# A change to a kernel

A Trainium2 kernel in raw Bass. Each change is traced through the code before it is run; then its result is given, and at the end why.

## The inputs

The reference program's inputs, by name, type and shape:

~~~text
x: float32 [4, 512, 512]
ctx_2048: float32 [4, 512, 512]
mask_BxS2_bk0: bool [4, 512]
L0_attn_q_w: float32 [512, 512]
L0_attn_q_b: float32 [512]
L0_attn_kv_w: float32 [1024, 512]
L0_attn_kv_b: float32 [1024]
L0_attn_o_w: float32 [512, 512]
L0_xattn_gamma: float32 []
L0_ffn_w_gate: float32 [2048, 512]
L0_ffn_w_up: float32 [2048, 512]
L0_ffn_w_down: float32 [512, 2048]
L1_attn_Wqkv: float32 [512, 1536]
L1_attn_bqkv: float32 [1536]
L1_attn_Wo: float32 [512, 512]
L1_attn_bo: float32 [512]
L1_ffn_gate_up_packed: int32 [2816, 64]
L1_ffn_gate_up_scales: float16 [4, 2816]
L1_ffn_down_packed: int32 [512, 176]
L1_ffn_down_scales: float16 [11, 512]
~~~

## The kernel

This version passes the check below. Parts that the changes do not touch are left out, as marked.

~~~python
from contextlib import ExitStack
import concourse.bass as bass
import numpy as np
from concourse import mybir
F32 = mybir.dt.float32
F32R = mybir.dt.float32r
BF16 = mybir.dt.bfloat16
F16 = mybir.dt.float16
I32 = mybir.dt.int32
U32 = mybir.dt.uint32
U8 = mybir.dt.uint8
U16 = mybir.dt.uint16
# ... lines 13 to 15 left out
P = 128
B, S, D = 4, 512, 512
NT = S // P
NF = D // P
# ... lines 20 to 23 left out
class Memory:
    def __init__(self, nc, tiles, names, stage):
        self.nc, self.tiles, self.names, self.stage, self.sems = nc, tiles, names, stage, []
    def sbuf(self, name, shape, dt=F32, side="left"):
        return self.tiles.enter_context(self.nc.sbuf_tensor(f"{self.stage}_{name}", shape, dt, side=side))
    def sem(self, name):
        self.sems.append(self.names.enter_context(self.nc.semaphore(f"{self.stage}_{name}")))
        return self.sems[-1]
class Past:
    def __init__(self, norm, names, sems):
# ... lines 34 to 41 stand in the diff
    def __init__(self, nc, ctx, n):
        self.stats = ctx.enter_context(nc.sbuf_tensor(f"norm{n}_stats", [P, NT, 6], F32))
        self.mean_var = ctx.enter_context(nc.sbuf_tensor(f"norm{n}_mean_var", [P, NT, 2], F32))
        self.var = ctx.enter_context(nc.sbuf_tensor(f"norm{n}_var_eps", [P, NT], F32))
        self.rstd = ctx.enter_context(nc.sbuf_tensor(f"norm{n}_rstd", [P, NT], F32))
        self.power = ctx.enter_context(nc.sbuf_tensor(f"norm{n}_power", [P, NT], F32))
def transpose_tiles(pe, bank, source, ident, tiles=4):
# ... lines 49 to 51 left out
def split_matmuls(pe, bank, lhs, rhs, tiles, before=None):
# ... lines 53 to 58 left out
def wait_apart(eng, past, *waits):
    eng.wait_ge(past, 1)
    for sem, value in waits:
        eng.wait_ge(sem, value)
def there(b, t):
    return 0 <= b * NT + t < B * NT
def wait_tile(eng, sem, b, t, per=1, k=None):
# ... lines 66 to 75 left out
class Norm:
    def __init__(self, m, X, tiles):
        self.X, self.stats, self.mean_var = X, tiles.stats, tiles.mean_var
        self.var, self.rstd, self.power = tiles.var, tiles.rstd, tiles.power
        self.power_set, self.summed, self.measured, self.averaged, self.var_ready, self.rstd_ready, self.normed = (
            m.sem(n) for n in ("power_set", "summed", "measured", "averaged", "var_ready", "rstd_ready", "normed"))
    def constants(self, dve):
        dve.memset(self.power[:], -0.5).then_inc(self.power_set, 1)
    def statistics(self, dve, b, t):
        wait_apart(dve, self.power_set, (self.summed, b * NT + t + 1))
        dve.bn_stats(self.stats[:, t, :], self.X[:, b, t, :]).then_inc(self.measured, 1)
        wait_apart(dve, self.power_set, (self.measured, b * NT + t + 1))
        dve.bn_aggr(self.mean_var[:, t, :], self.stats[:, t, :]).then_inc(self.averaged, 1)
    def variance(self, dve, b):
        dve.wait_ge(self.averaged, (b + 1) * NT)
        dve.tensor_scalar(self.var[:], self.mean_var[:, :, 1], LN_EPS, None, ALU.add).then_inc(self.var_ready, 1)
    def scale(self, dve, b, tiles=range(NT)):
        for t in tiles:
            dve.wait_ge(self.rstd_ready, b + 1)
            dve.tensor_scalar(self.X[:, b, t, :], self.X[:, b, t, :], self.mean_var[:, t, 0:1], self.rstd[:, t:t + 1],
                              ALU.subtract, ALU.mult).then_inc(self.normed, 1)
    def root(self, pool, b):
        pool.wait_ge(self.var_ready, b + 1)
        pool.tensor_tensor(self.rstd[:], self.var[:], self.power[:], ALU.pow).then_inc(self.rstd_ready, 1)
class TileNorm:
    def __init__(self, m, X, tiles):
        self.X, self.stats, self.mean_var = X, tiles.stats, tiles.mean_var
        self.var, self.rstd, self.power = tiles.var, tiles.rstd, tiles.power
        self.power_set, self.summed, self.measured, self.averaged, self.var_ready, self.rstd_ready, self.normed = (
            m.sem(n) for n in ("power_set", "summed", "measured", "averaged", "var_ready", "rstd_ready", "normed"))
# ... lines 106 to 109 left out
    def statistics(self, dve, b, t):
        if not there(b, t):
            return
        i = t % NT
        wait_apart(dve, self.power_set, (self.summed, b * NT + t + 1))
        dve.bn_stats(self.stats[:, i, :], self.tile(b, t)).then_inc(self.measured, 1)
        wait_apart(dve, self.power_set, (self.measured, b * NT + t + 1))
        dve.bn_aggr(self.mean_var[:, i, :], self.stats[:, i, :]).then_inc(self.averaged, 1)
        wait_tile(dve, self.averaged, b, t)
        dve.tensor_scalar(self.var[:, i:i + 1], self.mean_var[:, i, 1:2], LN_EPS, None,
                          ALU.add).then_inc(self.var_ready, 1)
    def root(self, pool, b, t):
        if not there(b, t):
            return
        i = t % NT
        wait_tile(pool, self.var_ready, b, t)
        pool.tensor_tensor(self.rstd[:, i:i + 1], self.var[:, i:i + 1], self.power[:, 0:1], ALU.pow).then_inc(self.rstd_ready, 1)
    def scale(self, dve, b, t):
        if not there(b, t):
            return
        i = t % NT
        wait_tile(dve, self.rstd_ready, b, t)
        dve.tensor_scalar(self.tile(b, t), self.tile(b, t), self.mean_var[:, i, 0:1], self.rstd[:, i:i + 1],
# ... lines 133 to 143 stand in the diff
        v_column = m.sbuf("v_column", [P, NF])
# ... lines 145 to 151 stand in the diff
        qkT = m.sbuf("qkT", [P, 2, NQ, S], F32R)
        v = m.sbuf("v", [P, 2, NT, D], F32R)
        probs = m.sbuf("probs", [P, NT, S])
        pT = m.sbuf("pT", [P, 2, NT, S], F32R)
# ... lines 156 to 158 left out
        norm = Norm(m, X, norm_tiles)
# ... lines 160 to 171 left out
        place = {group: n for n, group in enumerate(order)}
# ... lines 173 to 182 left out
        qk_ready, qk_rotated, qk_summed, qk_high, qk_low = (
            m.sem(n) for n in ("qk_ready", "qk_rotated", "qk_summed", "qk_high", "qk_low"))
        v_ready, v_biased, v_high, v_low = (m.sem(n) for n in ("v_ready", "v_biased", "v_high", "v_low"))
        scores_ready, neg_ready, probs_ready, p_turned, p_high, p_low = (
            m.sem(n) for n in ("scores_ready", "neg_ready", "probs_ready", "p_turned", "p_high", "p_low"))
# ... lines 188 to 195 left out
        def _(sp):
            for f in range(NF):
                sp.dma_start(x_raw[0][:, f], rows(xT_in[0])[:, f]).then_inc(xt_loaded[f], 16)
# ... lines 199 to 201 left out
            for c in range(NF):
                sp.dma_start(columns(w_raw[1], c), columns(rows(qk_wT[1]), c)).then_inc(k_loaded[c], 16)
            sp.dma_start(v_raw, rows(v_w)).then_inc(v_loaded, 16)
            sp.dma_start(o_raw, rows(o_wT)).then_inc(o_loaded, 16)
            def x_in_place(b):
                sp.dma_start(X[:, b], rows(x_in[b])).then_inc(x_loaded[b], 16)
            sp.wait_ge(w_low, NQ)
            for f in range(NF):
                sp.dma_start(xt[:, f], rows(xT_in[1])[:, f]).then_inc(xt_loaded[f], 16)
# ... lines 211 to 214 left out
            x_in_place(1)
            x_in_place(2)
            for b in range(2, B):
# ... lines 218 to 223 stand in the diff
                pool.wait_ge(qk_rotated, b * NQ + o + 1)
                if b * NQ + o >= 2:
                    pool.wait_ge(qk_high, b * NQ + o - 1)
                    pool.wait_ge(qk_low, b * NQ + o - 1)
# ... lines 228 to 230 left out
            def low(b, o):
                pool.wait_ge(qk_high, b * NQ + o + 1)
                pool.tensor_tensor(qkT[:, 1, o], qk[:, o % 2], qkT[:, 0, o].bitcast(F32), ALU.subtract).then_inc(qk_low, 1)
            for b in range(B):
                for o in range(NQ):
                    add(b, o)
                    if o >= 1:
                        low(b, o - 1)
# ... lines 239 to 245 stand in the diff
                act.dma_start(columns(w_raw[0], c), columns(rows(qk_wT[0]), c)).then_inc(q_loaded[c], 16)
            def x_highs(b):
                for f in range(NF):
# ... lines 249 to 251 left out
                    act.activation(xT[:, 0, f], x_raw[b][:, f], ACT.Copy).then_inc(x_high, 1)
# ... lines 253 to 256 left out
            def qk_highs(b, o):
                act.wait_ge(qk_summed, b * NQ + o + 1)
                if b and o == 0:
                    act.wait_ge(scores_ready, b * NT)
# ... lines 261 to 296 left out
        def _(dve):
# ... lines 298 to 307 left out
            def rotate(b, o):
# ... lines 309 to 314 left out
                for half in range(2):
                    to = slice(64 * half, 64 * half + 64)
                    at = slice(64 - 64 * half, 128 - 64 * half)
# ... lines 318 to 327 left out
            for b in range(B):
# ... lines 329 to 351 left out
                for t in range(NT):
                    dve.wait_ge(scores_ready, b * NT + t + 1)
# ... lines 354 to 366 left out
                dve.wait_ge(inverted, b + 1)
                dve.wait_ge(x_loaded[b], 16)
                for t in range(NT):
# ... lines 370 to 379 stand in the diff
                n = place[group]
                if n >= 4:
                    pe.wait_ge(*freed(*order[n - 4]))
                return bank(*group)[:]
            def project(b, o):
                w, c = divmod(o, NF)
# ... lines 386 to 389 left out
                split_matmuls(pe, take("qk", b, o), lambda a, k: wT[:, a, k, w, c * P:(c + 1) * P],
                              lambda a, k: xT[:, a, k], NF).then_inc(qk_ready, 1)
            def turn(b, t):
# ... lines 393 to 395 left out
                transpose_tiles(pe, banks[t], probs[:, t].rearrange("p (s n) -> p s n", s=NT), ident).then_inc(p_turned, 1)
# ... lines 397 to 400 left out
            for e in range(NF):
                to = take("fold", 0, e)
# ... lines 403 to 406 left out
            to = take("bias", 0, 0)
# ... lines 408 to 411 left out
            for b in range(B):
# ... lines 413 to 419 left out
                for t in range(NT):
                    split_matmuls(pe, take("scores", b, t), lambda a, k: qkT[:, a, k, t * P:(t + 1) * P],
                                  lambda a, k: qkT[:, a, NF + k], NF).then_inc(scores_ready, 1)
# ... lines 423 to 435 left out
        return Past(norm, names, m.sems)
class TernaryWeights:
    FF = 4 * D
    CHUNK = FF
# ... lines 440 to 452 stand in the diff
        raw = [self.raw[n // 4][:, n % 4] for n in range(8)]
        self.chunks = raw + [raw[n] for n in (2, 3, 6, 7)]
        halves = [raw[n].bitcast(BF16)[:, h * self.CHUNK:(h + 1) * self.CHUNK] for n in (0, 1, 4, 5) for h in range(2)]
        self.homes = [self.first[:]] + halves[:7]
    def load(self, sp, n, sources):
        w, c = divmod(n, 4)
        columns = rows(sources[w])[:, :, c * D:(c + 1) * D] if w < 2 else rows(sources[w])[:, 4 * c:4 * c + 4]
        sp.dma_start(self.chunks[n].rearrange("p (k n) -> p k n", k=4), columns).then_inc(self.loaded[n], 16)
    def sum(self, act, n, half, junk=None):
        w, c = divmod(n, 4)
        junk = self.first[:].bitcast(F32) if junk is None else junk
        act.wait_ge(self.loaded[n], 16)
        act.wait_ge(self.summed, 2 * n + half)
        act.activation(junk, self.chunks[n][:, half * 1024:half * 1024 + 1024], ACT.Abs,
                       accum_out=self.sums[:, w, 2 * c + half:2 * c + half + 1]).then_inc(self.summed, 1)
    def total(self, dve, of, n):
        dve.wait_ge(self.summed, 8 * of.stop)
        dve.tensor_reduce(self.sums2[:, of], self.sums[:, of], AX, ALU.add).then_inc(self.totals, 1)
    def means(self, dve, of, bank, n):
        dve.wait_ge(self.spread, n)
        dve.tensor_scalar(self.mean[:, of], bank, 1.0 / float(self.FF * D), self.EPS, ALU.mult, ALU.max).then_inc(self.measured, 1)
        dve.wait_ge(self.measured, n)
        dve.reciprocal(self.rate[:, of], self.mean[:, of]).then_inc(self.rated, 1)
    def shift(self, dve, n):
        dve.wait_ge(self.rated, n // 8 + 1)
        dve.tensor_scalar(self.chunks[n], self.chunks[n], self.rate[:, n // 4:n // 4 + 1], ROUND, ALU.mult,
# ... lines 479 to 481 left out
        dve.tensor_scalar(self.chunks[n], self.chunks[n], ROUND + 1, ROUND - 1, ALU.min, ALU.max).then_inc(self.clipped, 1)
    def keep(self, act, n, home=None):
# ... lines 484 to 508 stand in the diff
        neg = m.sbuf("neg", [P, 2, TILES])
        total = m.sbuf("total", [P, 2, TILES])
        inverse = m.sbuf("inverse", [P, 2, TILES])
        spread = m.sbuf("spread", [P, 2, D])
        part = m.sbuf("part", [P, 2, D])
# ... lines 514 to 522 stand in the diff
        inverted, o_ready, spread_ready, spread_kept, scaled = (
            m.sem(n) for n in ("inverted", "o_ready", "spread_ready", "spread_kept", "scaled"))
        def kept(n):
            g, k = divmod(n, TILES)
# ... lines 527 to 530 left out
        def turned_tile(n):
            g, k = divmod(n, TILES)
            h, q = divmod(k, NF)
            return (pT[:, g % 2, h, :, q * P:(q + 1) * P], banks[3 + n % 2][:].rearrange("p (l q) -> p l q", l=NF))
        @block.sync
        def _(sp):
            past.over(sp)
            sp.dma_start(gamma[:], gamma_in.to_broadcast([P, 1])).then_inc(gamma_loaded, 16)
# ... lines 539 to 551 stand in the diff
                    sp.dma_start(cT[:, b % 2], rows(ctxT_in[b])).then_inc(cT_loaded[b % 2], 16)
                if FIRST_LOAD <= g < FIRST_LOAD + 8:
                    weights.load(sp, g - FIRST_LOAD, w_ternary)
            for n in (8, 9):
                sp.wait_ge(weights.kept, n - 5)
                weights.load(sp, n, w_ternary)
        @block.gpsimd
        def _(pool):
            past.over(pool)
# ... lines 561 to 593 stand in the diff
        @block.scalar
        def _(act):
            past.over(act)
            for n in range(ALL + TILES + 1):
                g, k = divmod(n, TILES)
# ... lines 599 to 605 left out
                if 0 <= t < ALL and t % TILES in BY_ACT:
# ... lines 607 to 609 left out
                    to, source = turned_tile(t)
                    act.activation(to, source, ACT.Copy).then_inc(kept_by_act, 1)
# ... lines 612 to 617 left out
                if k in (3, 5) and FIRST_SUM <= g < FIRST_SUM + 8:
                    weights.sum(act, g - FIRST_SUM, (3, 5).index(k))
                if (g, k) in KEEP_AT:
                    weights.keep(act, KEEP_AT.index((g, k)))
        @block.vector
        def _(dve):
            past.over(dve)
            norm.constants(dve)
            dve.wait_ge(gamma_loaded, 16)
# ... lines 627 to 632 stand in the diff
                t = n - LAG
                if 0 <= t < ALL and t % TILES not in BY_ACT:
                    dve.wait_ge(p_turned, t + 1)
                    if t // TILES >= 2:
                        dve.wait_ge(o_ready, t // TILES - 1)
                    to, source = turned_tile(t)
                    dve.tensor_copy(to, source).then_inc(kept_by_dve, 1)
                if k == 2 and 1 <= g <= PAIRS:
# ... lines 641 to 645 left out
                if k == 1 and 2 <= g <= PAIRS + 1:
# ... lines 647 to 651 left out
                    dve.tensor_tensor(part[:, j % 2], banks[5 + j % 2][:], spread[:, j % 2], ALU.mult).then_inc(scaled, 1)
                if k == 3 and 2 <= g <= PAIRS + 1:
                    norm.statistics(dve, 0, g - 2)
                if k == 4 and 3 <= g <= PAIRS + 2:
                    norm.scale(dve, 0, g - 3)
                if g == MEANS - 1 and k == 6:
                    weights.total(dve, slice(0, 2), 1)
                if g == MEANS and k == 5:
                    weights.means(dve, slice(0, 2), banks[7][:, 0:2], 1)
                if (g, k) in SHIFT_AT:
                    weights.shift(dve, SHIFT_AT.index((g, k)))
                if (g, k) in CLIP_AT:
# ... lines 664 to 676 stand in the diff
                        last = pe.matmul(banks[n % 3][:], xS[:, g % 2, h, q * P:(q + 1) * P], part_of_c[:, g % 2, h],
                                         start=c == 0, stop=c == 1)
                    last.then_inc(scores_ready, 1)
                if g == MEANS and k == 3:
# ... lines 681 to 683 left out
                    pe.matmul(banks[7][:, 0:2], weights.ones[:], weights.sums2[:, 0:2], start=True,
                              stop=True).then_inc(weights.spread, 1)
                t = n - LAG
                if 0 <= t < ALL:
# ... lines 688 to 693 stand in the diff
                    j, f0 = g - 1, k - 4
                    b, pair = divmod(j, NT)
                    if f0 == 0:
# ... lines 697 to 701 left out
                    for f in (f0, f0 + 1):
                        for hh in range(NH):
                            at = slice(DH * hh, DH * hh + DH)
                            last = pe.matmul(banks[5 + j % 2][at, :], cT[:, b % 2, f, pair * P + DH * hh:pair * P + DH * hh + DH],
                                             pT[:, j % 2, hh, f], start=f == 0, stop=f == NF - 1)
                    if f0 == 2:
                        last.then_inc(o_ready, 1)
                        pe.wait_ge(gamma_ready, 1)
# ... lines 710 to 714 left out
                        for qq in range(NF):
                            for hh in range(NH):
                                at = slice(DH * hh, DH * hh + DH)
# ... lines 718 to 721 left out
def ternary_ffn(nc, block, names, past, w_ternary, weights, hadamard, X, norm_tiles, banks, ident):
    FF = 4 * D
    NA = FF // P
    CH = FF // D
    TILES = B * NT
# ... lines 727 to 729 left out
    with ExitStack() as ctx:
# ... lines 731 to 739 left out
        rate = m.sbuf("rate", [P, NT])
# ... lines 741 to 753 left out
        norm = TileNorm(m, X, norm_tiles)
# ... lines 755 to 781 left out
        place = {use: n for n, use in enumerate(order)}
# ... lines 783 to 807 left out
        def _(act):
            past.over(act)
            SUM_AT = ((0, 2), (0, 3), (1, 0), (1, 1), (1, 2), (1, 3), (2, 0), (2, 1))
            def silus(t, c):
# ... lines 812 to 819 left out
                if (t, c) in SUM_AT:
                    n, half = divmod(SUM_AT.index((t, c)), 2)
# ... lines 822 to 967 left out
        def _(pe):
# ... lines 969 to 988 left out
            def step(t):
                gate_up(t, 0)
                gate_up(t, 1)
                if tile(t - 3):
                    pe.wait_ge(yq_ready, t - 2)
                    for g in range(2):
                        to = take("yT", t - 3, g).bitcast(BF16)
# ... lines 996 to 998 left out
                if tile(t - 2):
                    pe.wait_ge(butterfly, 3 * (t - 1))
                    for g in range(CH):
                        to = take("zT", t - 2, g)
# ... lines 1003 to 1010 left out
                if tile(t - 2):
                    for c in range(CH):
                        pe.wait_ge(zT_ready, CH * (t - 2) + c + 1)
                        to = take("y", t - 2, c)
# ... lines 1015 to 1018 left out
                if tile(t + 1):
                    n = t + 1
                    pe.wait_ge(q_ready, n + 1)
                    to = take("qT", n, 0).bitcast(BF16)
# ... lines 1023 to 1041 left out
def causal_attention(nc, block, names, past, gpsimd_copies, wqkv, qk_bias, v_bias, wo, bo_row, later, own_head, X, norm_tiles, banks, ident):
    DH, GH = 32, 4
    GROUPS = B * NF
    STEPS = 11
    SCALE = DH ** -0.5
    MASKED = -10000.0
    TILE = (3, 3, 3, 3, 2, 2, 2, 2, 1, 1, 0)
    FIRST = (0, 1, 2, 3, 0, 1, 2, 3, 0, 2, 0)
    HEADS = (1, 1, 1, 1, 1, 1, 1, 1, 2, 2, 4)
# ... lines 1051 to 1054 left out
    BY_ACT = (1, 3, 4, 5, 7, 8, 9)
# ... lines 1056 to 1064 left out
    with ExitStack() as ctx:
# ... lines 1066 to 1075 left out
        xT = m.sbuf("xT", [P, 2, NF, S], F32R)
# ... lines 1077 to 1093 left out
        norm = Norm(m, X, norm_tiles)
# ... lines 1095 to 1107 left out
        qk_ready, qk_high, qk_low, v_ready, v_kept, sums_ready, tails_kept = (
            m.sem(n) for n in ("qk_ready", "qk_high", "qk_low", "v_ready", "v_kept", "sums_ready", "tails_kept"))
        q_stacked, k_stacked = ([m.sem(f"{x}_stacked_by_sync"), by_gpsimd] for x, by_gpsimd in zip("qk", gpsimd_copies))
        scores_ready, masked, tops_ready, neg_ready, probs_ready, p_turned, kept_by_act, kept_by_dve = (
            m.sem(n) for n in ("scores_ready", "masked", "tops_ready", "neg_ready", "probs_ready", "p_turned",
                               "kept_by_act", "kept_by_dve"))
# ... lines 1114 to 1121 left out
        def raw(n):
            at = (pT[:].rearrange("p r h t -> p (r h t)"), oT[:].rearrange("p f s -> p (f s)"),
# ... lines 1124 to 1134 left out
        def unit_kept(n):
            G, u = divmod(n, NU)
            first = sum(one in BY_ACT for one in range(u))
# ... lines 1138 to 1140 left out
        def tile(n):
            G, k = divmod(n, STEPS)
            i, h, heads = TILE[k], FIRST[k], HEADS[k]
# ... lines 1144 to 1146 left out
        def stack(eng, G, j, by):
            to, stacked = ((qS, q_stacked), (kS, k_stacked))[j]
            eng.wait_ge(qk_low, 2 * G + j + 1)
            if G >= 2 and j == 0:
                eng.wait_ge(scores_ready, (G - 1) * STEPS)
            for c, part in enumerate(PARTS[j]):
                for h in (2 * by, 2 * by + 1):
                    eng.dma_start(to[DH * c:DH * c + DH, G % 2, h].bitcast(F32),
                                  qk[DH * h:DH * h + DH, j, part].bitcast(F32)).then_inc(stacked[by], 16)
        @block.sync
        def _(sp):
            past.over(sp)
            sp.dma_start(bias[:], qk_bias).then_inc(bias_loaded, 16)
            for n, (w, c) in enumerate(pieces):
                if n == 4:
                    stack(sp, 0, 0, 0)
                    stack(sp, 0, 1, 0)
                sp.dma_start(raw(n), piece(rows(wqkv), w, c)).then_inc(w_loaded[n], 16)
            sp.dma_start(w_o[:], rows(wo)).then_inc(wo_loaded, 16)
            for to, source in ((v_column[:], v_bias), (bo, bo_row.to_broadcast([P, D])),
                               (step_in[:], later[:, :, 0:LATER]), (own, own_head[0:LATER])):
                sp.dma_start(to, source).then_inc(consts, 16)
# ... lines 1169 to 1174 stand in the diff
            pool.memset(lowest[:], MASKED).then_inc(masks, 1)
            for i in range(NT):
                pool.memset(count[:, i * GH:(i + 1) * GH], float(P * (NT - 1 - i))).then_inc(masks, 1)
# ... lines 1178 to 1182 left out
            pool.wait_ge(masks, 4 + NT)
            pool.tensor_copy(mask[:], wT[:, 0:P]).then_inc(masks, 1)
            stack(pool, 0, 0, 1)
# ... lines 1186 to 1193 stand in the diff
                    stack(pool, G, 0, 1)
                    stack(pool, G, 1, 1)
                if g == 2:
# ... lines 1197 to 1200 left out
            norm.root(pool, B - 1)
        @block.scalar
        def _(act):
# ... lines 1204 to 1206 left out
            def x_highs(b, f, bank):
                act.wait_ge(x_turned, b * NF + f + 1)
                act.activation(xT[:, 0, f], banks[bank][:], ACT.Copy).then_inc(x_high, 1)
            def high(G, j):
                act.wait_ge(qk_ready, 2 * G + j + 1)
# ... lines 1212 to 1240 left out
            def exps(n):
                G = n // STEPS
                view, i, h, heads, columns = tile(n)
# ... lines 1244 to 1248 left out
                for one in range(heads):
                    at = columns.start + one
# ... lines 1251 to 1285 left out
        def _(dve):
# ... lines 1287 to 1315 left out
            def tops(n):
                G, k = divmod(n, STEPS)
                view, i, h, heads, columns = tile(n)
# ... lines 1319 to 1413 left out
        def _(pe):
# ... lines 1415 to 1424 left out
            def project(G, j, n):
                at = slice(j * D + G % NF * P, j * D + (G % NF + 1) * P)
# ... lines 1427 to 1459 left out
            def score(n):
                G, k = divmod(n, STEPS)
                view, i, h, heads, _ = tile(n)
# ... lines 1463 to 1578 left out
GU = 1408
NI = GU // P
class Fp4Weights:
    UNPACK = 2.0 ** 14
    NG = 4
    ROOM = 3
    def __init__(self, nc, ctx, names):
        GW = 2 * P
        m = self.m = Memory(nc, ctx, names, "fp4_weights")
        self.values = m.sbuf("values", [P, self.NG, NI, GW], F32R)
        self.raw = m.sbuf("raw", [P, self.NG, self.ROOM, GW], U16)
        self.bits = m.sbuf("bits", [P, 2, self.NG, GW], U16)
        self.size = m.sbuf("size", [P, self.NG, GW], U16)
        self.shift = m.sbuf("shift", [P, 1], I32)
        self.scales16 = m.sbuf("scales16", [P, self.NG * NI * 2], F16)
        self.scales = m.sbuf("scales", [P, self.NG, NI, 2])
        self.x_sorted = m.sbuf("x_sorted", [P, NT, D])
        self.loaded = [m.sem(f"loaded_{slot}") for slot in range(self.ROOM)]
        self.scales_loaded, self.scaled, self.shifts_set, self.fields, self.packed, self.unpacked, self.sorted_x = (
            m.sem(n) for n in ("scales_loaded", "scaled", "shifts_set", "fields", "packed", "unpacked", "sorted_x"))
    def load(self, sp, i, gu_packed):
        words = gu_packed.rearrange("(g j) i c -> j g i c", g=self.NG)
        if i >= self.ROOM:
            sp.wait_ge(self.packed, i - self.ROOM + 1)
        for nibble in range(4):
            sp.dma_start(self.raw[32 * nibble:32 * nibble + 32, :, i % self.ROOM],
                         words[:, :, i]).then_inc(self.loaded[i % self.ROOM], 16)
# ... lines 1606 to 1613 left out
    def cut(self, dve, i):
# ... lines 1615 to 1618 left out
        bits, raw, size = (a.bitcast(U32) for a in (self.bits[:, i % 2], self.raw[:, :, i % self.ROOM], self.size[:]))
# ... lines 1620 to 1632 left out
def memory_attention(nc, block, names, past, ctx_in, ctxT_in, mask_in, weights, fp4_in, X, norm_tiles, banks, ident):
    SCALE = D ** -0.5
    DROPPED = 2.0 ** 105
    TILES = B * NT
# ... lines 1637 to 1641 left out
    with ExitStack() as stack:
        m = Memory(nc, stack, names, "memory")
        raw_turned = m.sbuf("raw_turned", [P, NF, S])
        raw = m.sbuf("raw", [P, NT, D])
# ... lines 1646 to 1651 left out
        xT = m.sbuf("xT", [P, 2, 2, NF, P], F32R)
# ... lines 1653 to 1660 left out
        norm = TileNorm(m, X, norm_tiles)
# ... lines 1662 to 1667 left out
        scores_ready, tops_ready, neg_ready, probs_ready, p_turned, p_high, p_low = (
            m.sem(n) for n in ("scores_ready", "tops_ready", "neg_ready", "probs_ready", "p_turned", "p_high", "p_low"))
# ... lines 1670 to 1676 left out
        def _(sp):
            past.over(sp)
            gu_packed, gu_scales = fp4_in
            def key_piece(b, k):
                sp.wait_ge(key_low, max(NF * (b - 1) + k + 1, 0))
                sp.dma_start(raw_turned[:, k], rows(ctxT_in[b])[:, k]).then_inc(key_loaded[k], 16)
            def value_piece(b, k):
                sp.wait_ge(value_low, max(NT * (b - 1) + k + 1, 0))
                sp.dma_start(raw[:, k], rows(ctx_in[b])[:, k]).then_inc(value_loaded[k], 16)
            def load_mask(b):
                sp.wait_ge(drop_ready, b)
                sp.dma_start(mask[:], mask_in[b].to_broadcast([P, S])).then_inc(mask_loaded, 16)
# ... lines 1689 to 1697 left out
            for i in range(weights.ROOM):
                weights.load(sp, i, gu_packed)
            for k in range(NT):
# ... lines 1701 to 1706 stand in the diff
                if t == 0 and b + 1 < B:
                    load_mask(b + 1)
                    for k in range(NT):
                        value_piece(b + 1, k)
                for i in range(weights.ROOM, NI):
                    if CUT_AT[i - weights.ROOM] + 1 == s:
                        weights.load(sp, i, gu_packed)
        @block.gpsimd
        def _(pool):
            past.over(pool)
            def make_drop(b):
# ... lines 1718 to 1721 left out
                pool.tensor_scalar(drop[:, b % 2], mask[:], DROPPED, -DROPPED, ALU.mult, ALU.add).then_inc(drop_ready, 1)
            def low(b, k):
                pool.wait_ge(value_high, NT * b + k + 1)
                pool.tensor_tensor(values[:, b % 2, 1, k], raw[:, k], values[:, b % 2, 0, k].bitcast(F32),
                                   ALU.subtract).then_inc(value_low, 1)
            pool.wait_ge(norm.power_set, 1)
            make_drop(0)
            for k in range(NT):
# ... lines 1730 to 1737 stand in the diff
                for piece in next_pieces(s, VALUES_AT):
                    low(*piece)
        @block.scalar
        def _(act):
            past.over(act)
            def x_highs(s):
                act.wait_ge(x_turned, s + 1)
                if s >= 2:
                    act.wait_ge(scores_ready, s - 1)
                act.activation(xT[:, s % 2, 0], tiles(banks[s % 2]), ACT.Copy).then_inc(x_high, 1)
# ... lines 1748 to 1752 left out
            def key(b, k):
                act.wait_ge(key_loaded[k], 16 * (b + 1))
                if b >= 2:
                    act.wait_ge(scores_ready, NT * (b - 1))
# ... lines 1757 to 1910 left out
def fp4_ffn(nc, block, names, past, weights, d_packed, d_scales, out, X, norm_tiles, banks, ident):
    UNPACK = 2.0 ** 14
    RMS_EPS = 1e-6
    NG = 4
    STEPS = B * NI
    SLOTS = 3
    ENDS = [(b, range(NT)) for b in range(B - 1)] + [(B - 1, range(0, 2)), (B - 1, range(2, NT))]
    with ExitStack() as stack:
# ... lines 1919 to 1925 left out
        xT = m.sbuf("xT", [P, 2, NG, S], F32R)
# ... lines 1927 to 1933 left out
        norm = Norm(m, X, norm_tiles)
# ... lines 1935 to 1949 left out
        def scale(n, g, half):
            return scales[:, g, n % NI, half:half + 1]
        def columns(end):
            b, tiles = end
            return slice(tiles.start, tiles.stop)
        @block.sync
        def _(sp):
# ... lines 1957 to 1962 stand in the diff
                    sp.dma_start(rows(out[b])[:, t], X[:, b, t, :]).then_inc(stored, 16)
            sp.wait_ge(stored, 16 * B * NT)
        @block.gpsimd
        def _(pool):
            past.over(pool)
            def low(n):
                pool.wait_ge(h_high, n + 1)
                pool.tensor_tensor(hT[:, n % SLOTS, 1], up[:, n % 2], hT[:, n % SLOTS, 0].bitcast(F32),
                                   ALU.subtract).then_inc(h_low, 1)
            def invert(k):
                pool.wait_ge(meaned, k + 1)
                at = columns(ENDS[k])
                pool.tensor_tensor(inverse[:, at], mean_square[:, at], norm.power[:, at], ALU.pow).then_inc(rooted, 1)
            def root(k):
                pool.wait_ge(norm.var_ready, k + 1)
                at = columns(ENDS[k])
                pool.tensor_tensor(norm.rstd[:, at], norm.var[:, at], norm.power[:, at], ALU.pow).then_inc(norm.rstd_ready, 1)
# ... lines 1980 to 1987 stand in the diff
                pool.tensor_tensor(gate[:, n % 2, 0], gate[:, n % 2, 0], gate[:, n % 2, 1], ALU.add).then_inc(gate_summed, 1)
                if n:
# ... lines 1990 to 1994 left out
                pool.tensor_tensor(up[:, n % 2], up[:, n % 2], gate[:, n % 2, 0], ALU.mult).then_inc(h_ready, 1)
# ... lines 1996 to 2001 left out
        def _(act):
# ... lines 2003 to 2008 left out
            def first(n):
# ... lines 2010 to 2058 left out
        def _(dve):
            past.over(dve)
            norm.constants(dve)
            def d_cut(i):
                slot, parts = source(i)
# ... lines 2064 to 2104 left out
            def mean(k):
                b, tiles = ENDS[k]
                dve.wait_ge(squared, b * NT + tiles.stop)
                at = columns(ENDS[k])
# ... lines 2109 to 2115 left out
            def variance(k):
                b, tiles = ENDS[k]
                dve.wait_ge(norm.averaged, b * NT + tiles.stop)
                at = columns(ENDS[k])
                dve.tensor_scalar(norm.var[:, at], norm.mean_var[:, at, 1], LN_EPS, None, ALU.add).then_inc(norm.var_ready, 1)
# ... lines 2121 to 2165 left out
        def _(pe):
# ... lines 2167 to 2180 left out
            def sums(n, g, half, ready):
# ... lines 2182 to 2239 left out
def decoder_kernel(nc, ins, out):
    with ExitStack() as ctx:
        X = ctx.enter_context(nc.sbuf_tensor("X", [P, B, NT, D], F32))
        eye = ctx.enter_context(nc.sbuf_tensor("eye", [P, P], F32))
        norm_tiles = [NormTiles(nc, ctx, n) for n in range(2)]
        banks = [ctx.enter_context(nc.psum_tensor(f"bank{n}", [P, 512], F32)) for n in range(8)]
        ident = eye[:]
        eye_ready = ctx.enter_context(nc.semaphore("eye_ready"))
        gpsimd_copies = [ctx.enter_context(nc.semaphore(f"{x}_stacked_by_gpsimd")) for x in "qk"]
        with nc.Block() as block:
# ... lines 2250 to 2256 left out
            @block.tensor
            def _(pe):
                pe.wait_ge(eye_ready, 2)
# ... lines 2260 to 2273 stand in the diff
            causal = causal_attention(nc, block, names(), ternary, gpsimd_copies, i["wqkv"], i["causal_bias"], i["causal_v_bias"], i["wo"], i["bo"],
                                      i["later"], i["own_head"], X, norm_tiles[1], banks, ident)
            ternary.names.close()
            weight_names.close()
            with ExitStack() as shared:
                weights = Fp4Weights(nc, shared, names())
                fp4_in = (i["gu_packed"], i["gu_scales"])
                memory = memory_attention(nc, block, names(), causal, i["ctx"], i["ctxT"], i["mask"], weights, fp4_in, X, norm_tiles[0], banks, ident)
# ... lines 2282 to 2284 left out
        with nc.Block() as block:
            @block.gpsimd
            def _(pool):
                for sem in [eye_ready] + gpsimd_copies + weights.m.sems + fp4.sems:
                    pool.sem_clear(sem)
def rope_tables():
    half = P // 2
    inv_freq = (np.float32(1.0) / np.float32(10000.0) ** (np.arange(half, dtype=np.float32) / np.float32(half)))
    angles = np.arange(S, dtype=np.float32)[None, :] * inv_freq.astype(np.float32)[:, None]
    cos, sin = np.cos(angles).astype(np.float32), np.sin(angles).astype(np.float32)
# ... lines 2295 to 2307 left out
def lay_out(a):
    cos, sin = (np.stack([t * np.float32(P ** -0.5), t], axis=1) for t in rope_tables())
    later, own_head = causal_tables()
    ca = np.ascontiguousarray
    qk_bias = np.concatenate([a["L0_attn_q_b"], a["L0_attn_kv_b"][:D]]).reshape(2 * NF, P)
# ... lines 2313 to 2348 left out
~~~

## The check

Each version is built for the chip and then run in the instruction-level simulator with its race detector on. The run must end, and the outputs must be finite and agree with the reference within bounds. A version can fail by a data race, a semaphore race, a deadlock, NaN or inf, wrong values, a read of memory that it has not written, or a refusal by the build. The simulator fills memory that was never written with NaN and refuses most reads of bytes that still belong to an earlier tile.

## Change 1, to the kernel above

~~~diff
--- before.py
+++ after.py
@@ -34,8 +34,8 @@
         self.norm, self.names, self.sems = norm, names, sems
     def over(self, eng):
         eng.wait_ge(self.norm.summed, B * NT)
-    def clear(self, eng, variance):
-        eng.wait_ge(variance, 1)
+    def clear(self, eng, variance, n=1):
+        eng.wait_ge(variance, n)
         for sem in self.sems:
             eng.sem_clear(sem)
 class NormTiles:
@@ -133,11 +133,12 @@
                           ALU.subtract, ALU.mult).then_inc(self.normed, 1)
 def rows(ap):
     return ap.rearrange("(t p) n -> p t n", p=P)
-def rope_attention(nc, block, names, x_in, xT_in, qk_wT, v_w, o_wT, qk_bias, qk_bias_turned, v_bias, cos, sin, X, norm_tiles, banks, ident):
+def rope_attention(nc, block, names, pairs, x_in, xT_in, qk_wT, v_w, o_wT, qk_bias, qk_bias_turned, v_bias, cos, sin, X, norm_tiles, banks, ident):
     NQ = 2 * NF
     with ExitStack() as ctx:
         m = Memory(nc, ctx, names, "rope")
         wT = m.sbuf("wT", [P, 2, NF, 2, D], F32R)
+        xt = m.sbuf("xt", [P, NF, S])
         fold = m.sbuf("fold", [P, 2, NF, D], F32R)
         bias = m.sbuf("bias", [P, NQ])
         bias_turned = m.sbuf("bias_turned", [P, NQ])
@@ -145,7 +146,6 @@
         fold_bias = m.sbuf("fold_bias", [P, D])
         cosT = m.sbuf("cosT", [P, 2, S])
         sinT = m.sbuf("sinT", [P, 2, S])
-        xt = m.sbuf("xt", [P, NF, S])
         xT = m.sbuf("xT", [P, 2, NF, S], F32R)
         rot = m.sbuf("rot", [P, 2, 2, S])
         qk = m.sbuf("qk", [P, 2, S])
@@ -218,6 +218,10 @@
                 sp.wait_ge(x_low, b * NF)
                 for f in range(NF):
                     sp.dma_start(xt[:, f], rows(xT_in[b])[:, f]).then_inc(xt_loaded[f], 16)
+            sp.wait_ge(norm.normed, NT)
+            sp.wait_ge(qk_ready, B * NQ)
+            pairs.load(sp, 0)
+            pairs.load(sp, 1)
         @block.gpsimd
         def _(pool):
             def add(b, o):
@@ -239,7 +243,8 @@
                     if b and o == 5:
                         norm.root(pool, b - 1)
                 low(b, NQ - 1)
-            norm.root(pool, B - 1)
+            pairs.stack(pool, 0)
+            pairs.stack(pool, 1)
         @block.scalar
         def _(act):
             for c in range(NF):
@@ -370,10 +375,6 @@
                     dve.wait_ge(out_ready, b * NT + t + 1)
                     dve.scalar_tensor_tensor(out=X[:, b, t, :], in0=bank("out", b, t)[:], scalar=inverse[:, t:t + 1],
                                              in1=X[:, b, t, :], op0=ALU.mult, op1=ALU.add).then_inc(norm.summed, 1)
-            for t in range(NT):
-                norm.statistics(dve, B - 1, t)
-            norm.variance(dve, B - 1)
-            norm.scale(dve, B - 1)
         @block.tensor
         def _(pe):
             def take(*group):
@@ -440,13 +441,13 @@
     EPS = 1e-5
     def __init__(self, nc, ctx, names):
         m = self.m = Memory(nc, ctx, names, "weights")
-        self.raw = [m.sbuf(f"raw{w}", [P, 4, self.CHUNK]) for w in range(2)]
-        self.first = m.sbuf("first", [P, self.CHUNK], BF16)
-        self.sums = m.sbuf("sums", [P, 3, 8])
-        self.sums2 = m.sbuf("sums2", [P, 3])
-        self.mean = m.sbuf("mean", [P, 3])
-        self.rate = m.sbuf("rate", [P, 3])
-        self.ones = m.sbuf("ones", [P, P])
+        self.raw = [m.sbuf(f"raw{w}", [P, 4, self.CHUNK], side="right") for w in range(2)]
+        self.first = m.sbuf("first", [P, self.CHUNK], BF16, side="right")
+        self.sums = m.sbuf("sums", [P, 3, 8], side="right")
+        self.sums2 = m.sbuf("sums2", [P, 3], side="right")
+        self.mean = m.sbuf("mean", [P, 3], side="right")
+        self.rate = m.sbuf("rate", [P, 3], side="right")
+        self.ones = m.sbuf("ones", [P, P], side="right")
         self.loaded = [m.sem(f"loaded_{n}") for n in range(12)]
         self.ones_set, self.summed, self.totals, self.spread, self.measured, self.rated, self.shifted, self.clipped, self.kept = (
             m.sem(n) for n in ("ones_set", "summed", "totals", "spread", "measured", "rated", "shifted", "clipped", "kept"))
@@ -484,25 +485,60 @@
         act.wait_ge(self.clipped, n + 1)
         act.wait_ge(self.kept, n)
         act.activation(self.homes[n] if home is None else home, self.chunks[n], ACT.Copy, bias=-ROUND).then_inc(self.kept, 1)
-def head_attention(nc, block, names, past, ctx_in, ctxT_in, gamma_in, w_ternary, weights, X, norm_tiles, banks, ident):
+class HeadPairs:
+    SCALE = 64 ** -0.5
+    def __init__(self, nc, names, ctx_in, X):
+        m = self.m = Memory(nc, None, names, "pairs")
+        self.ctx_in, self.X = ctx_in, X
+        self.start = -(-nc.sbuf_base // 32) * 32
+        def place(name, n, dt):
+            return nc.alloc_sbuf_tensor_at(f"pairs_{name}", [P, 2, 2, D], dt, offset=self.start + n * 4 * 4 * D)
+        self.xd, self.cd = place("xd", 0, F32), place("cd", 1, F32)
+        self.xS, self.cH, self.cL = place("xS", 2, F32R), place("cH", 3, F32R), place("cL", 4, F32R)
+        self.loaded = [m.sem(f"loaded_{slot}") for slot in range(2)]
+        self.scaled_x, self.high_c, self.high_x, self.low_c, self.stacked = (
+            m.sem(n) for n in ("scaled_x", "high_c", "high_x", "low_c", "stacked"))
+    def room(self, m):
+        return m.sbuf("pairs", [P, 5, 2, 2, D])
+    def load(self, sp, g):
+        b, pair = divmod(g, NT)
+        for half in range(2):
+            for h in range(2):
+                to, at = slice(64 * half, 64 * half + 64), slice(64 * h, 64 * h + 64)
+                sp.dma_start(self.xd[to, g % 2, h], self.X[at, b, pair, :]).then_inc(self.loaded[g % 2], 16)
+                sp.dma_start(self.cd[to, g % 2, h],
+                             self.ctx_in[b, pair * P + 64 * h:pair * P + 64 * h + 64]).then_inc(self.loaded[g % 2], 16)
+    def stack(self, pool, g):
+        xd, cd, xS, cH, cL = (tile[:, g % 2] for tile in (self.xd, self.cd, self.xS, self.cH, self.cL))
+        pool.wait_ge(self.loaded[g % 2], 128 * (g // 2 + 1))
+        pool.tensor_scalar(cH, cd, 1.0, 1.0, ALU.mult, ALU.mult).then_inc(self.high_c, 1)
+        pool.tensor_scalar(xd, xd, self.SCALE, 1.0, ALU.mult, ALU.mult).then_inc(self.scaled_x, 1)
+        pool.wait_ge(self.scaled_x, g + 1)
+        pool.tensor_scalar(xS, xd, 1.0, 1.0, ALU.mult, ALU.mult).then_inc(self.high_x, 1)
+        pool.wait_ge(self.high_c, g + 1)
+        pool.tensor_tensor(cL, cd, cH.bitcast(F32), ALU.subtract).then_inc(self.low_c, 1)
+        pool.wait_ge(self.high_x, g + 1)
+        pool.wait_ge(self.low_c, g + 1)
+        pool.tensor_tensor(xS[64:P], xd[64:P], xS[64:P].bitcast(F32), ALU.subtract).then_inc(self.stacked, 1)
+        pool.wait_ge(self.stacked, g + 1)
+def head_attention(nc, block, names, past, pairs, ctxT_in, gamma_in, w_ternary, weights, X, norm_tiles, banks, ident):
     DH, NH = 64, 2
     TILES = NH * NF
     PAIRS = B * NT
     ALL = PAIRS * TILES
-    SCALE = DH ** -0.5
     LAG = 3
     BY_ACT = (1, 3, 4, 6, 7)
     FIRST_LOAD, FIRST_SUM, MEANS = 1, 3, 13
+    PAST_STATISTICS_AT = ((0, 3), (0, 5), (0, 7), (1, 0))
+    PAST_SCALE_AT = ((3, 0), (3, 2), (3, 5), (3, 7))
+    CLEAR_AT = 6
     SHIFT_AT = ((14, 2), (14, 7), (15, 6), (16, 2))
     CLIP_AT = ((14, 6), (15, 2), (15, 7), (16, 6))
     KEEP_AT = ((15, 5), (16, 1), (16, 3), (16, 6))
     with ExitStack() as ctx:
         m = Memory(nc, ctx, names, "heads")
-        xd = m.sbuf("xd", [P, 2, NH, D])
-        cd = m.sbuf("cd", [P, 2, NH, D])
-        xS = m.sbuf("xS", [P, 2, NH, D], F32R)
-        cH = m.sbuf("cH", [P, 2, NH, D], F32R)
-        cL = m.sbuf("cL", [P, 2, NH, D], F32R)
+        pairs.room(m)
+        xS, cH, cL = pairs.xS, pairs.cH, pairs.cL
         cT = m.sbuf("cT", [P, 2, NF, S])
         probs = m.sbuf("probs", [P, 4, D])
         pT = m.sbuf("pT", [P, 2, NH, NF, D])
@@ -514,9 +550,7 @@
         gamma = m.sbuf("gamma", [P, 1])
         gamma_eye = m.sbuf("gamma_eye", [P, P])
         norm = TileNorm(m, X, norm_tiles)
-        gamma_loaded, gamma_ready, scaled_x, high_c, high_x, low_c, stacked = (
-            m.sem(n) for n in ("gamma_loaded", "gamma_ready", "scaled_x", "high_c", "high_x", "low_c", "stacked"))
-        loaded = [m.sem(f"loaded_{slot}") for slot in range(2)]
+        gamma_loaded, gamma_ready = m.sem("gamma_loaded"), m.sem("gamma_ready")
         cT_loaded = [m.sem(f"cT_loaded_{slot}") for slot in range(2)]
         scores_ready, neg_ready, probs_ready, p_turned, kept_by_act, kept_by_dve = (
             m.sem(n) for n in ("scores_ready", "neg_ready", "probs_ready", "p_turned", "kept_by_act", "kept_by_dve"))
@@ -539,13 +573,11 @@
             for g in range(PAIRS):
                 b, pair = divmod(g, NT)
                 if g >= 2:
-                    sp.wait_ge(stacked, g - 1)
-                for half in range(2):
-                    for h in range(NH):
-                        to, at = slice(64 * half, 64 * half + 64), slice(64 * h, 64 * h + 64)
-                        sp.dma_start(xd[to, g % 2, h], X[at, b, pair, :]).then_inc(loaded[g % 2], 16)
-                        sp.dma_start(cd[to, g % 2, h],
-                                     ctx_in[b, pair * P + 64 * h:pair * P + 64 * h + 64]).then_inc(loaded[g % 2], 16)
+                    sp.wait_ge(pairs.stacked, g - 1)
+                    sp.wait_ge(past.norm.normed, NT * (b + 1))
+                    pairs.load(sp, g)
+                if g == CLEAR_AT:
+                    past.clear(sp, norm.var_ready, 3)
                 if pair == 1:
                     if b >= 2:
                         sp.wait_ge(o_ready, (b - 1) * NT)
@@ -561,33 +593,18 @@
             pool.memset(weights.ones[:], 1.0).then_inc(weights.ones_set, 1)
             pool.wait_ge(norm.power_set, 1)
             def stack(g):
-                slot = g % 2
-                pool.wait_ge(loaded[slot], 128 * (g // 2 + 1))
-                if g >= 2:
-                    pool.wait_ge(scores_ready, (g - 1) * TILES)
-                pool.tensor_scalar(cH[:, slot], cd[:, slot], 1.0, 1.0, ALU.mult, ALU.mult).then_inc(high_c, 1)
-                pool.tensor_scalar(xd[:, slot], xd[:, slot], SCALE, 1.0, ALU.mult, ALU.mult).then_inc(scaled_x, 1)
-                pool.wait_ge(scaled_x, g + 1)
-                pool.tensor_scalar(xS[:, slot], xd[:, slot], 1.0, 1.0, ALU.mult, ALU.mult).then_inc(high_x, 1)
-                pool.wait_ge(high_c, g + 1)
-                pool.tensor_tensor(cL[:, slot], cd[:, slot], cH[:, slot].bitcast(F32), ALU.subtract).then_inc(low_c, 1)
-                pool.wait_ge(high_x, g + 1)
-                pool.wait_ge(low_c, g + 1)
-                pool.tensor_tensor(xS[64:P, slot], xd[64:P, slot], xS[64:P, slot].bitcast(F32),
-                                   ALU.subtract).then_inc(stacked, 1)
-                pool.wait_ge(stacked, g + 1)
+                pool.wait_ge(scores_ready, (g - 1) * TILES)
+                pairs.stack(pool, g)
             def add(g):
                 b, pair = divmod(g, NT)
                 pool.wait_ge(scaled, g + 1)
                 pool.tensor_tensor(X[:, b, pair, :], part[:, g % 2], X[:, b, pair, :], ALU.add).then_inc(norm.summed, 1)
-            stack(0)
-            stack(1)
             for g in range(PAIRS):
                 if g + 2 < PAIRS:
                     stack(g + 2)
+                if g == 0:
+                    past.norm.root(pool, B - 1)
                 add(g)
-                if g == 1:
-                    past.clear(pool, norm.var_ready)
                 if g >= 1:
                     norm.root(pool, 0, g - 1)
             norm.root(pool, 0, PAIRS - 1)
@@ -627,6 +644,12 @@
             dve.tensor_scalar(gamma_eye[:], ident, gamma[:, 0:1], None, ALU.mult).then_inc(gamma_ready, 1)
             for n in range((PAIRS - 1) * TILES + 29):
                 g, k = divmod(n, TILES)
+                if (g, k) in PAST_STATISTICS_AT:
+                    past.norm.statistics(dve, B - 1, PAST_STATISTICS_AT.index((g, k)))
+                if (g, k) == (1, 1):
+                    past.norm.variance(dve, B - 1)
+                if (g, k) in PAST_SCALE_AT:
+                    past.norm.scale(dve, B - 1, (PAST_SCALE_AT.index((g, k)),))
                 if n < ALL:
                     dve.wait_ge(scores_ready, n + 1)
                     dve.tensor_reduce(neg[:, g % 2, k:k + 1], banks[n % 3][:], AX, ALU.max, negate=True).then_inc(neg_ready, 1)
@@ -664,13 +687,12 @@
                     weights.clip(dve, CLIP_AT.index((g, k)))
         @block.tensor
         def _(pe):
-            past.over(pe)
             for n in range(ALL + TILES):
                 g, k = divmod(n, TILES)
                 h, q = divmod(k, NF)
                 if n < ALL:
                     if k == 0:
-                        pe.wait_ge(stacked, g + 1)
+                        pe.wait_ge(pairs.stacked, g + 1)
                     if n >= 3:
                         pe.wait_ge(probs_ready, n - 2)
                     for c, part_of_c in enumerate((cH, cL)):
@@ -688,6 +710,8 @@
                     pe.wait_ge(probs_ready, t + 1)
                     if t >= 2:
                         pe.wait_ge(*kept(t - 2))
+                    else:
+                        past.over(pe)
                     transpose_tiles(pe, banks[3 + t % 2], probs[:, t % 4].rearrange("p (l q) -> p l q", l=NF),
                                     ident).then_inc(p_turned, 1)
                 if g >= 1 and k in (4, 6):
@@ -1169,6 +1193,8 @@
             for G in range(1, GROUPS):
                 stack(sp, G, 0, 0)
                 stack(sp, G, 1, 0)
+                if G == NF + 5:
+                    past.clear(sp, norm.var_ready)
         @block.gpsimd
         def _(pool):
             past.over(pool)
@@ -1186,8 +1212,6 @@
             stack(pool, 0, 1, 1)
             for G in range(1, GROUPS + 1):
                 b, g = divmod(G, NF)
-                if G == NF + 3:
-                    past.clear(pool, norm.var_ready)
                 if b and g == 3:
                     norm.root(pool, b - 1)
                 if G < GROUPS:
@@ -1701,6 +1725,8 @@
                 value_piece(1, k)
             for s in range(1, TILES):
                 b, t = divmod(s, NT)
+                if s == 6:
+                    past.clear(sp, norm.var_ready)
                 if t == NT - 1 and b + 2 < B:
                     for k in range(NF):
                         key_piece(b + 2, k)
@@ -1730,8 +1756,6 @@
                 low(0, k)
             for s in range(TILES + 2):
                 b, t = divmod(s, NT)
-                if s == 2:
-                    past.clear(pool, norm.var_ready)
                 norm.root(pool, 0, s - 2)
                 if t == DROP_AT and b + 1 < B:
                     make_drop(b + 1)
@@ -1957,6 +1981,7 @@
             past.over(sp)
             sp.dma_start(d_raw[:], d_packed).then_inc(d_loaded, 16)
             sp.dma_start(d_scale[:], d_scales.to_broadcast([4, 32, 5, D])).then_inc(ds_loaded, 16)
+            past.clear(sp, norm.var_ready)
             for b in range(B):
                 for t in range(NT):
                     sp.wait_ge(norm.normed, b * NT + t + 1)
@@ -1980,8 +2005,6 @@
             pool.wait_ge(norm.power_set, 1)
             for n in range(STEPS):
                 b, i = divmod(n, NI)
-                if n == NI + 5:
-                    past.clear(pool, norm.var_ready)
                 if b and i == 5:
                     root(b - 1)
                 pool.wait_ge(gate_odd, 2 * n + 2)
@@ -2260,14 +2283,17 @@
             def names():
                 return ctx.enter_context(ExitStack())
             i = ins
-            rope = rope_attention(nc, block, names(), i["x"], i["xT"], (i["q_wT"], i["k_wT"]), i["v_w"], i["o_wT"],
+            heads_names = names()
+            pairs = HeadPairs(nc, heads_names, i["ctx"], X)
+            rope = rope_attention(nc, block, names(), pairs, i["x"], i["xT"], (i["q_wT"], i["k_wT"]), i["v_w"], i["o_wT"],
                                   i["qk_bias"], i["qk_bias_turned"], i["v_bias"], i["cos"], i["sin"], X, norm_tiles[0], banks, ident)
             with ExitStack() as shared:
                 weight_names = names()
                 weights = TernaryWeights(nc, shared, weight_names)
                 w_ternary = (i["w_gate"], i["w_up"], i["w_down"])
-                heads = head_attention(nc, block, names(), rope, i["ctx"], i["ctxT"], i["gamma"], w_ternary, weights, X, norm_tiles[1], banks, ident)
+                heads = head_attention(nc, block, heads_names, rope, pairs, i["ctxT"], i["gamma"], w_ternary, weights, X, norm_tiles[1], banks, ident)
                 rope.names.close()
+                heads.sems += pairs.m.sems
                 ternary = ternary_ffn(nc, block, names(), heads, w_ternary, weights, i["hadamard"], X, norm_tiles[0], banks, ident)
                 heads.names.close()
             ternary.sems += weights.m.sems
~~~

### Trace

1. The hunks, in order.
- `clear` takes a threshold `n`.
- Rope: `xt` moves directly behind `wT`. SP gains two waits and `pairs.load` 0 and 1. Pool swaps the last `root` for `stack` 0 and 1. DVE loses the batch 3 normalisation.
- `TernaryWeights` buffers go to `side="right"`.
- `HeadPairs` is new: five tiles at a fixed offset, with its own semaphores.
- Heads: buffers come from `pairs`. SP gains a wait on `past.norm.normed` and a clear at `g == 6`. Pool gains `past.norm.root`, and DVE gains rope's batch 3 statistics, variance and scale. PE's `over` moves to transposes 0 and 1.
- Causal, memory and fp4: the clears move from Pool to SP.
- `decoder_kernel`: names are opened earlier, and `heads.sems += pairs.m.sems` is added.

2. Placement. Each pair tile is 2*2*512*4 = 8192 bytes per partition, so the five take 40960. In rope, `wT` takes 2*4*2*512*4 = 32768 bytes and `xt` 4*512*4 = 8192, which is also 40960. Thus `xd`, `cd`, `xS` and `cH` lie on `wT`, and `cL` on `xt`. In heads, `room` reserves the same 40960 bytes first on the left, since the weights are now on the right. `fold` and everything behind it stay untouched by the pair tiles.

3. Are `wT` and `xt` dead when `pairs.load(sp, 0)` writes? SP waits `qk_ready, B * NQ` = 32. Those are the last `project` matmuls, the readers of `wT`. They consume `xT` of batch 3, which is built from `xt`, so its readers have finished too. `stack` writes `cL` only after `loaded` reaches 128, behind that same wait. X batch 0 is read after `norm.normed` reaches 4. This closes.

4. Counts of `loaded`: one load issues 2 halves * 2 h * 2 DMAs = 8 DMAs, so 128. `stack(g)` waits 128*(g//2+1): 128 for g=0 and 1, 256 for g=2 and 3. The slot is reused only after `stacked, g - 1`, which is `stack(g-2)`. That agrees.

5. Operands of the Pool work are all in SBUF, so the GPSIMD ban on PSUM is not touched. Each dependent Pool instruction has a wait on its producer (`scaled_x`, `high_c`, `high_x`), as the Trainium skill's GPSIMD reference asks where cores could differ.

6. PE without `over` at the start: n = 0, 1, 2 write banks 0, 1, 2 after `pairs.stacked` 1. Rope's `turn` writes `banks[t]`, whose readers make `pT`. The PE's own `out` matmuls, which consume `pT`, come earlier on its queue. The waits before those, and the banks that `bank()` picks, are left out. From n=3 on, `probs_ready` 1 comes from ACT, which passed its own `over`. Transposes to banks 3 and 4 have `past.over(pe)`. No fault is visible in the printed lines.

7. The deferred normalisation. DVE runs statistics at (0,3), (0,5), (0,7), (1,0), waiting for rope `summed` 13 to 16, all reached after `over`. Variance at (1,1) waits `averaged` 16. Pool at g=0 runs `stack(2)` and then `past.norm.root(pool, 3)`, which waits rope `var_ready` 4. Could these form a cycle? DVE reaches (1,1), n=9, on scores of pair 1, which need only `stacked` 2. `add(0)` waits `scaled` 1, from DVE (2,1), which needs `stack(2)`, already done. There is no cycle. The scales at (3,0), (3,2), (3,5), (3,7) bring rope's `normed` from 12 to 16.

8. The SP loop in heads, by hand. g=0 and 1: no load. g=2 and 3: `stacked` 1 and 2, and `normed` 4, already met. g=4 and 5: b=1, `normed` 8, met in rope. g=6: b=1, `sp.wait_ge(pairs.stacked, 5)`, `normed` 8, load, then `past.clear(sp, norm.var_ready, 3)`.

9. Is that clear late enough for the other engines? Heads `var_ready` 3 is the TileNorm add at DVE (4,3). It follows DVE's scale at (3,7), Pool's rope root, and PE transposes 0 and 1. It also needs `summed` 3 from `add(2)`, hence ACT's work on early pairs. All their rope waits lie behind them, and nothing increments a rope semaphore later.

10. What does the clear reach? `for sem in self.sems` runs over `m.sems`, returned by `Past(norm, names, m.sems)`. `norm = Norm(m, X, norm_tiles)` builds `normed` through `m.sem("normed")`, and `sem` appends to `self.sems`. So rope's `normed` is in the list and falls from 16 to 0 at g=6.

11. Does SP wait on it afterwards? g=7: divmod(7, 4) gives b=1, pair=3. The lines under `if g >= 2` run again: `sp.wait_ge(past.norm.normed, NT * (b + 1))`, a wait for 8 on a cleared semaphore. The increments that made it 16 came from rope's scales and the four DVE scales of pair 3, all finished. Heads' `norm.scale` increments the heads semaphore of the same short name, created under stage "heads", not this one. The wait never ends.

12. Followed on: `pairs.load(sp, 7)` is never issued. Slot 1 has had g=1, 3, 5, so `loaded[1]` stays at 384. Pool's `stack(7)` waits 128*4 = 512, PE's n=56 waits `pairs.stacked` 8, and ACT and DVE follow. Ternary's later blocks need heads' `summed` 16. Everything stops.

13. Could something report before that? The clear and the following wait are both on SP, in program order, so they are not an unordered clear. `sem_clear` was already used on Pool; on SP it is a sequencer operation, of the kind the Trainium skill's overview assigns to that engine.

14. Remaining places. Causal's clear on SP at G=9, memory's at s=6 and fp4's before its stores each wait for the stage's own first variance. Those come after the hang. Right-side weights: 2*32 KiB + 4 KiB plus small tiles, a total unchanged in heads. Rope's footprint is unchanged.

15. Weighing: one fault is certain on every schedule, the `normed` wait at g=7 after its own engine cleared it at g=6. The overlay, bank and cycle suspicions closed or rest on hidden lines without evidence of a fault. The forecast is a hang in the heads stage, with SP waiting for 8 on a semaphore left at 0.

Verdict before the run: it deadlocks (chance of passing: 4 in 100).

### Result

The version deadlocked.

~~~text
DeadlockException: Deadlock detected!
simulate(): machine quiescent with 10 timeline(s) still parked — deadlock:
  Core 0: SP is stuck at I-2389 (DMACopy, kernel.py:508): rope_normed (Sem116) is 0 and must be >= 8. Everything found on this core that adds to it has run; DVE I-3604 (TensorScalarPtr, kernel.py:95) is the last in program order.
  Core 0: PE is stuck at I-4797 (EventSemaphore, just before kernel.py:699): pairs_stacked (Sem109) is 7 and must be >= 8. PL I-2582 (TensorTensor, kernel.py:522) would add 1, but comes 5 instructions after I-2574, where PL is stuck; 8 more instructions would add to it.
  Core 0: PL is stuck at I-2574 (TensorScalarPtr, kernel.py:514): pairs_loaded_1 (Sem104) is 384 and must be >= 512. SP I-2389 (DMACopy, kernel.py:508) would add 16, but SP is stuck at it; 39 more instructions would add to it.
  Core 0: DVE is stuck at I-3734 (TensorReduce, kernel.py:655): heads_scores_ready (Sem194) is 56 and must be >= 57. PE I-4799 (Matmult, kernel.py:699) would add 1, but comes 2 instructions after I-4797, where PE is stuck; 71 more instructions would add to it.
  Core 0: ACT is stuck at I-3020 (EventSemaphore, just before kernel.py:
~~~

## Trying a fix

Step 11 found it: SP's own clear at `g == 6` leaves `rope_normed` at 0, so the `g == 7` wait for 8 never ends; PE, Pool and DVE follow. A repair must retain the batch 3 ordering: wait for 16 before clearing, then skip later waits.

~~~diff
--- before.py
+++ after.py
@@ -575,7 +575,9 @@
                 if g >= 2:
                     sp.wait_ge(pairs.stacked, g - 1)
-                    sp.wait_ge(past.norm.normed, NT * (b + 1))
+                    if g <= CLEAR_AT:
+                        sp.wait_ge(past.norm.normed, NT * (b + 1))
                     pairs.load(sp, g)
                 if g == CLEAR_AT:
+                    sp.wait_ge(past.norm.normed, B * NT)
                     past.clear(sp, norm.var_ready, 3)
                 if pair == 1:
~~~

SP counts `normed` to 16 before the clear, so every later X load is behind rope's scales and needs no further wait. The DVE scale at (3,7) needs only pairs already loaded, and the old clear already waited for (4,3), so no cycle arises. No space or count changes. The main risk is a race or a fault in a later stage, in left-out lines, which the hang at pair 7 hid. Chance of passing: 82 in 100.

The patched version passed the check.

The patch cures the fault: no SP wait on rope's `normed` follows the clear. It keeps the clear at `g == CLEAR_AT` and the deferred normalisation. The new wait for 16 also puts the batch 3 loads explicitly behind rope's scales, and gives up nothing visible. The pass, not on a chip, does not show that each hunk was needed. The other moved clears show no later printed wait on their cleared semaphores.

## Why change 1 failed

The rule comes from the code: a wait issued behind a clear on the same engine needs new increments, and none remain. Before the change, the clear stood on Pool after `add(1)`, and the printed SP load loop had no wait on rope's `normed`. A chip would be harmed: the Trainium skill's page on debugging hangs lists unsatisfiable semaphore waits as a cause of hangs.

The trace in hindsight. The forecast was right. Steps 10 and 11 decided it, and both hold: the clear reaches rope's `normed`, then SP waits on it again. Step 12's followed-on counts match the message. Step 6 on banks rested on left-out lines, as did step 8's "met in rope", since the call that scales batch 1 is not printed. Step 8's "already met" rests on a printed line, `sp.wait_ge(norm.normed, NT)`, which SP passes in rope. The first result settles step 7's question: no cycle stopped DVE before the deferred scales, since the last of them had run. The pass of the patched version with the same overlay supports steps 2 and 3, and with the clear still on SP it supports step 13, in the simulator only.

To carry over. When a clear of a past stage's semaphores moves, or a wait on one of them is added, list every wait on them on every engine, each loop trip counted. A wait whose count comes from increments made before the clear must be passed before the clear.
